# A change to a kernel

A Trainium2 kernel in raw Bass. Each change is traced through the code before it is run; then its result is given, and at the end why.

## The inputs

From the reference program:

~~~python
kernel_name = 'mk_adaln_ffn_d2_seqx_r8_8e58f4'
~~~

The reference program's inputs, by name, type and shape:

~~~text
x: float32 [4, 256, 256]
cond_2048: float32 [4, 256]
L0_cond_W_emb: float32 [256, 512]
L0_cond_b_emb: float32 [512]
L0_cond_g_norm: float32 [256]
L0_cond_W_qkv: float32 [256, 768]
L0_cond_g_q: float32 [16]
L0_cond_g_k: float32 [16]
L0_cond_W_out: float32 [256, 256]
L0_ffn_w1: float32 [1024, 256]
L0_ffn_b1: float32 [1024]
L0_ffn_w2: float32 [256, 1024]
L0_ffn_b2: float32 [256]
L1_cond_rms_weight: float32 [256]
L1_cond_Wk: float32 [256, 256]
L1_cond_Wo: float32 [256, 256]
L1_cond_ln_gamma: float32 [256]
L1_cond_ln_beta: float32 [256]
L1_ffn_W_syn: float32 [1024, 256]
L1_ffn_b_syn: float32 [1024]
L1_ffn_W_out: float32 [256, 1024]
L1_ffn_b_out: float32 [256]
L1_ffn_gamma: float32 [256]
L1_ffn_beta: float32 [256]
~~~

## The kernel

This version passes the check below. Parts that the changes do not touch are left out, as marked.

~~~python
from contextlib import ExitStack
import concourse.bass as bass
from concourse import mybir
F32 = mybir.dt.float32
BF16 = mybir.dt.bfloat16
FP16 = mybir.dt.float16
I32 = mybir.dt.int32
ALU = mybir.AluOpType
ACT = mybir.ActivationFunctionType
AX = mybir.AxisListType
P = 128
B, S, D = 4, 256, 256
T = B * S // P
TPB = S // P
KD = D // P
HEADS = 16
DH = D // HEADS
PAIRS = HEADS // 2
HID = 1024
FT = HID // P
BLK = 8
BLK_TOKENS = S // BLK
TOPK = max(1, int(HID * (1.0 - 0.9)))
ROUND = 1.5 * 2.0 ** 23
QMAX = 127.0
QK_SCALE = 8.0
COLS = {}
ROWS = {}
def _lay(table, names):
    at = 0
    for name, n in names:
        table[name] = (at, at + n)
        at += n
    return at
NCOLS = _lay(COLS, [("cond", KD * B), ("b_emb", 2 * KD), ("g_norm", KD), ("b1", FT), ("ln_gamma", KD),
                    ("ln_beta", KD)])
NROWS = _lay(ROWS, [("g_q", DH), ("g_k", DH), ("b2", D), ("b_out", D), ("gamma", D), ("beta", D),
                    ("ln_gamma", D), ("ln_beta", D), ("rms_w", D), ("query", D), ("b_syn", HID)])
NEWTON = (1.0, 0.8, 0.6, 0.4)
AIM = TOPK - 4.5
START = 1.2816 / 0.3989 / HID
STEP = 1.0 / 0.3989 / HID / (HID * 0.1755)
FLAT_ROUNDS = -(-TOPK // 8)
def build(nc, x, cols, rows, w_emb, w_qkv, w_out, w1, w2, wk_t, wo_t, wsyn_t, wout_t, out):
    ctx = ExitStack()
    with ctx:
        def sb(name, shape, dt=F32):
            return ctx.enter_context(nc.sbuf_tensor(name, shape, dt))
        def sem(name):
            return ctx.enter_context(nc.semaphore(name))
        pairs = [ctx.enter_context(nc.psum_tensor(f"banks{2 * i}{2 * i + 1}", [P, 1024], F32)) for i in range(4)]
        def bank(i):
            return pairs[i // 2][:, (i % 2) * 512:(i % 2) * 512 + 512]
        def projection(b):
            return (bank(4), bank(5), bank(7), bank(7)[:, D:2 * D])[b][:, 0:D]
        ident = sb("ident", [P, P])
        ident_h = sb("ident_h", [P, P], FP16)
        ones = sb("ones", [P, P])
        neg_half = sb("neg_half", [P, TPB])
        eps_x = sb("eps_x", [P, 1])
        eps_qk = sb("eps_qk", [P, 1])
        round_col = sb("round_col", [P, 1])
        block_of = sb("block_of", [P, P // BLK_TOKENS])
        rank8 = sb("rank8", [P, 8])
        ones8 = sb("ones8", [P, 8])
        newton_c = sb("newton_c", [P, len(NEWTON)])
        sel3 = sb("sel3", [96, P], BF16)
        col = sb("col", [P, NCOLS])
        row = sb("row", [P, NROWS])
        def c(name):
            return col[:, COLS[name][0]:COLS[name][1]]
        def r(name):
            return row[:, ROWS[name][0]:ROWS[name][1]]
        wemb = sb("wemb", [P, KD, 2 * D])
        wqkv = sb("wqkv", [P, KD, 3 * D])
        wout = sb("wout", [P, KD, D])
        w1s = sb("w1s", [P, FT, D])
        w2s = sb("w2s", [P, KD, HID])
        w1q = sb("w1q", [P, FT, D], FP16)
# ... lines 80 to 84 left out
        wsyn = sb("wsyn", [P, KD, HID])
        wfin = sb("wfin", [P, FT, D])
        tsyn = sb("tsyn", [P, KD, HID], FP16)
        tfin = wfin
        bsyn3 = w2s[0:96, 0, 0:HID // 2].bitcast(BF16)
        xs = sb("xs", [P, T, D])
        xr = sb("xr", [P, T, D])
        xnT = sb("xnT", [P, KD, B * S])
        early = sb("early", [P, 4, 2 * 2 * D])
# ... lines 94 to 108 left out
        hq = early[:, :, :].rearrange("p a n -> p (a n)").bitcast(FP16).rearrange("p (f n) -> p f n", f=FT)
        x1 = xs
        xb2 = sb("xb2", [P, T, D])
        x1b = wsyn[:, :, :].rearrange("p k n -> p (k n)").rearrange("p (t d) -> p t d", t=T)
# ... lines 113 to 178 left out
        att = sb("att", [P, KD, B])
        st1 = sb("st1", [P, T, 6])
        mv1 = sb("mv1", [P, T, 2])
        ve1 = sb("ve1", [P, T])
        rs1 = sb("rs1", [P, T])
# ... lines 184 to 192 left out
        j8 = sb("j8", [P, 8])
        j8b = sb("j8b", [P, 8])
        thresh = sb("thresh", [P, T])
        found = sb("found", [P, T])
        worst = sb("worst", [1, B])
        flag = sb("flag", [1, B], I32)
        st2 = sb("st2", [P, T, 6])
        mv2 = sb("mv2", [P, T, 2])
        ve2 = sb("ve2", [P, T])
        rs2 = sb("rs2", [P, T])
        ne2 = sb("ne2", [P, T])
        ld_x = [sem(f"ld_x{b}") for b in range(B)]
        (ld_col, ld_gain, ld_row, ld_emb, ld_qkv, ld_out, ld_w1, ld_w2, ld_wk, ld_wo, ld_syn, ld_fin) = [
            sem("ld_" + n) for n in "col gain row emb qkv out w1 w2 wk wo syn fin".split()]
        consts = sem("consts")
        casts = sem("casts")
        pool_step = sem("pool_step")
        dve_step = sem("dve_step")
        x_squared = sem("x_squared")
        x_rms = sem("x_rms")
        x_rstd = sem("x_rstd")
        x_scaled = sem("x_scaled")
        xT_ready = sem("xT_ready")
        xT_moved = sem("xT_moved")
        cond_ready = sem("cond_ready")
        mod_ready = sem("mod_ready")
        qk_ready = sem("qk_ready")
        v_ready = sem("v_ready")
        v_moved = sem("v_moved")
        qk_squared = sem("qk_squared")
        qk_summed = sem("qk_summed")
        qk_rms = sem("qk_rms")
        qk_rstd = sem("qk_rstd")
        qk_normed = sem("qk_normed")
        gg_ready = sem("gg_ready")
# ... lines 228 to 294 left out
        pr_ready = sem("pr_ready")
        ln_stats = sem("ln_stats")
        ln_rstd = sem("ln_rstd")
        xhat_ready = sem("xhat_ready")
# ... lines 299 to 306 left out
        z_ready = sem("z_ready")
        z_relu = sem("z_relu")
        guess = [sem(f"guess{i}") for i in range(len(NEWTON) + 1)]
        counted = [sem(f"counted{i}") for i in range(len(NEWTON))]
# ... lines 311 to 321 left out
        fin_ready = sem("fin_ready")
        stored = [sem("stored0"), sem("stored1")]
        N_CONST = 5
        POOL_F = (2, 6)
        ACT_F = (1, 3, 5, 7)
        steps = {"pool": 0, "dve": 0}
        def chain(eng, which, s, ins):
            steps[which] += 1
            ins.then_inc(s, 1)
            eng.wait_ge(s, steps[which])
        block = ctx.enter_context(nc.Block())
        @block.sync
        def _(sp):
# ... lines 335 to 343 left out
            for dst, src, s in ((w1s, w1, ld_w1), (wout, w_out, ld_out), (w2s, w2, ld_w2), (wsyn, wsyn_t, ld_syn),
                                (wfin, wout_t, ld_fin), (wk, wk_t, ld_wk), (wo, wo_t, ld_wo)):
                sp.dma_start(dst[:, :, :], src.rearrange("(k p) n -> p k n", p=P)).then_inc(s, 16)
            for t in range(T):
# ... lines 348 to 352 left out
        def _(pool):
            def step(ins):
                chain(pool, "pool", pool_step, ins)
            def rstd(out_, mean_sq, sums, scale, eps):
                step(pool.tensor_scalar(mean_sq, sums, scale, eps, ALU.mult, ALU.add))
                return pool.tensor_tensor(out_, mean_sq, neg_half[0:out_.shape[0], 0:out_.shape[1]], ALU.pow)
# ... lines 359 to 361 left out
            pool.memset(neg_half[:, :], -0.5)
            pool.memset(eps_x[:, :], 1e-6)
            pool.memset(eps_qk[:, :], 1e-6 / QK_SCALE ** 2)
            pool.memset(ones[:, :], 1.0).then_inc(consts, 1)
# ... lines 366 to 425 left out
            for t in range(0, T, 2):
                pool.wait_ge(f2_scaled, t + 1)
                pool.tensor_tensor(x1[:, t, :], xr[:, t, :], xb2[:, t, :], ALU.add).then_inc(x1_even, 1)
            pool.wait_ge(keys_sq, 1)
            rstd(rk[:, :], kms[:, :], kss[:, :], 1.0 / D, 1e-6).then_inc(keys_rstd, 1)
            for t in range(T):
                pool.tensor_tensor(x1b[:, t, :], x1[:, t, :], r("beta"), ALU.add).then_inc(x1b_ready, 1)
            def x2_gain(t):
                pool.wait_ge(xhat_ready, t + 1)
                pool.tensor_tensor(xb2[:, t, :], xr[:, t, :], r("ln_gamma"), ALU.mult).then_inc(x2g_ready, 1)
            def x2_bias(t):
                pool.wait_ge(x2g_ready, t + 1)
                pool.tensor_tensor(xb2[:, t, :], xb2[:, t, :], lnbo, ALU.add).then_inc(x2b_ready, 1)
            def x2_split(b):
                pool.wait_ge(x2T_moved, KD * (b + 1))
                pool.tensor_scalar(x2h[:, :, S * b:S * b + S], x2f[:, b % 2, :, :], 1.0, 1.0, ALU.mult,
                                   ALU.mult).then_inc(x2_hi, 1)
            def ln1(b):
                pool.wait_ge(ln_stats, TPB * (b + 1))
                t = slice(TPB * b, TPB * b + TPB)
                rstd(rs1[:, t], ve1[:, t], mv1[:, t, 1], 1.0, 1e-6).then_inc(ln_rstd, 1)
            def guess0(t):
                pool.wait_ge(z_relu, t + 1)
                pool.tensor_scalar(nt[:, t, 0:1], zsum[:, t:t + 1], -START, 0.0, ALU.mult, ALU.add).then_inc(guess[0], 1)
                step(pool.tensor_scalar(na[:, t, :], newton_c[:, :], zsum[:, t:t + 1], 1.0, ALU.mult, ALU.mult))
                pool.tensor_scalar(nb[:, t, :], na[:, t, :], float(HID - 2 * AIM), 0.0, ALU.mult, ALU.add)
# ... lines 452 to 462 left out
            def final_rstd(t):
                pool.wait_ge(x4_stats, t + 1)
                rstd(rs2[:, t:t + 1], ve2[:, t:t + 1], mv2[:, t, 1:2], 1.0, 1e-5).then_inc(x4_rstd, 1)
                pool.wait_ge(x4_rstd, t + 1)
                pool.tensor_scalar(ne2[:, t:t + 1], mv2[:, t, 0:1], rs2[:, t:t + 1], -1.0, ALU.mult,
                                   ALU.mult).then_inc(x4_shift, 1)
            def final_hat(t):
                pool.wait_ge(x4_shift, t + 1)
                if t >= 2:
                    pool.wait_ge(fin_ready, t - 1)
                pool.tensor_scalar(xh[:, t % 2, :], x4[:, t % 2, :], rs2[:, t:t + 1], ne2[:, t:t + 1], ALU.mult,
                                   ALU.add).then_inc(x4_hat, 1)
            def final_gain(t):
                pool.wait_ge(x4_hat, t + 1)
                pool.tensor_tensor(fin_g[:, t % 2, :], xh[:, t % 2, :], r("gamma"), ALU.mult).then_inc(x4_gained, 1)
            def final(t):
                pool.wait_ge(x4_gained, t + 1)
                if t >= 2:
                    pool.wait_ge(stored[t % 2], 16 * (t // 2))
                pool.tensor_tensor(fin[:, t % 2, :], fin_g[:, t % 2, :], x1b[:, t, :], ALU.add).then_inc(fin_ready, 1)
            pool.wait_ge(lnbo_ready, 1)
            ln1(0)
            ln1(1)
            x2_split(0)
            ln1(2)
            x2_split(1)
            ln1(3)
            guess0(0)
            guess0(1)
            for b in range(B + 2):
                one, two = TPB * b, TPB * b + 1
                done, last = TPB * (b - 2), TPB * (b - 2) - 1
                if 1 <= b < B:
                    guess0(one)
                    guess0(two)
                for i in range(len(NEWTON)):
                    if b < B:
                        newton(i, one)
                    if 1 <= b <= B and i < TPB:
                        x2_gain(TPB * (b - 1) + i)
                    if b == 0 and i < 2:
                        x2_split(2 + i)
                    if b >= 3 and i == 2:
                        final_rstd(last)
                    if b >= 3 and i == 3:
# ... lines 508 to 525 left out
        def _(act):
            def evac_xT(b):
                act.wait_ge(xT_ready, b + 1)
                for k in range(KD):
                    nc.scalar.activation(xnT[:, k, S * b:S * b + S], bank(0)[:, S * k:S * k + S], ACT.Identity,
                                         bias=mod_b[:, k, b:b + 1], scale=mod_a[:, k, b:b + 1]).then_inc(xT_moved, 1)
            def rms_x(b):
                act.wait_ge(ld_x[b], 16)
                for t in range(TPB * b, TPB * b + TPB):
                    nc.scalar.activation(early[:, t // 4, D * (t % 4):D * (t % 4) + D], xs[:, t, :], ACT.Square,
                                         accum_out=ssx[:, t:t + 1]).then_inc(x_squared, 1)
                act.wait_ge(x_squared, TPB * (b + 1))
                t = slice(TPB * b, TPB * b + TPB)
                nc.scalar.activation(msx[:, t], ssx[:, t], ACT.Sqrt, bias=eps_x[:, 0:1],
                                     scale=1.0 / D).then_inc(x_rms, 1)
            def rms_qk(t):
                act.wait_ge(qk_summed, t + 1)
                nc.scalar.activation(msq[:, t % 2, :], ssq[:, t % 2, :], ACT.Sqrt, bias=eps_qk[:, 0:1],
                                     scale=1.0 / (DH * QK_SCALE ** 2)).then_inc(qk_rms, 1)
            act.wait_ge(consts, 2)
            for b in range(B):
                rms_x(b)
            act.wait_ge(mod_ready, 1)
            evac_xT(0)
            def exponentiate(u):
                act.wait_ge(s_ready, u + 1)
                if u >= 4:
                    act.wait_ge(pv_done, (u - 4) // 2 + 1)
                nc.scalar.activation(probs[:, u % 4, :], pairs[u % 2][:, :], ACT.Exp, bias=nbound[:, 0:1],
                                     scale=DH ** -0.5 / QK_SCALE ** 2).then_inc(exp_done, 1)
            for t in range(T + 3):
                i = t % 2
                if t == T + 1:
                    act.wait_ge(gg_ready, 2)
                    exponentiate(0)
                if 3 <= t:
                    act.wait_ge(kT_ready, t - 2)
                    nc.scalar.activation(kT[:, :, P * (t - 3):P * (t - 2)],
# ... lines 564 to 571 left out
                    nc.scalar.activation(vaug[:, t, :, 0:DH],
                                         bank(3 + i)[:, 0:D].rearrange("p (h d) -> p h d", h=HEADS),
                                         ACT.Copy).then_inc(v_moved, 1)
                if 1 <= t <= T:
                    j = (t - 1) % 2
                    act.wait_ge(qk_normed, t)
                    if t >= 3:
                        act.wait_ge(qT_ready, t - 2)
                    nc.scalar.activation(qst[:, j, :, 0:2, :],
                                         qkn[:, j, 0, :].rearrange("p (h d) -> p h d", h=HEADS).unsqueeze(2)
                                         .broadcast_to([P, HEADS, 2, DH]), ACT.Copy).then_inc(q_hi, 1)
                if t < T:
                    rms_qk(t)
                    if i == 0 and t // TPB + 1 < B:
                        evac_xT(t // TPB + 1)
            for u in range(1, B * PAIRS):
                exponentiate(u)
            act.wait_ge(sx_ready, 1)
            nc.scalar.activation(tmp[:, :], yT[:, 1, :], ACT.Identity, bias=round_col[:, 0:1],
                                 scale=sx_inv[:, 0:1]).then_inc(y_scaled, 1)
            act.wait_ge(ld_col, 16)
            for f in range(FT):
                act.wait_ge(f1_ready, f + 1)
                nc.scalar.activation(hid[:, f, :], pairs[f % 2][:, :], ACT.Gelu,
                                     bias=col[:, COLS["b1"][0] + f:COLS["b1"][0] + f + 1],
                                     scale=sc1[:, f:f + 1]).then_inc(gelu_done, 1)
            act.wait_ge(sx_ready, 2)
            act.wait_ge(gelu_done, FT)
            for f in ACT_F:
                nc.scalar.activation(hid[:, f, :], hid[:, f, :], ACT.Identity, bias=round_col[:, 0:1],
                                     scale=sx_inv[:, 1:2]).then_inc(h_scaled, 1)
            act.wait_ge(keys_moved, 1)
            nc.scalar.activation(keys_j, keys, ACT.Square, accum_out=kss[:, :]).then_inc(keys_sq, 1)
            act.wait_ge(score_dif, 1)
            nc.scalar.activation(sexp[:, :, :], sdif[:, :, :], ACT.Exp).then_inc(score_exp, 1)
            def evac_x2T(b):
                act.wait_ge(x2T_ready, b + 1)
                if b >= 2:
                    act.wait_ge(x2_lo, b - 1)
                for k in range(KD):
                    nc.scalar.activation(x2f[:, b % 2, k, :], bank(6)[:, S * k:S * k + S], ACT.Identity,
                                         bias=col[:, COLS["ln_beta"][0] + k:COLS["ln_beta"][0] + k + 1],
                                         scale=col[:, COLS["ln_gamma"][0] + k:COLS["ln_gamma"][0] + k + 1]
                                         ).then_inc(x2T_moved, 1)
            counts = []
            def relu(t):
                act.wait_ge(z_ready, t + 1)
                if t >= 4:
                    act.wait_ge(hid_ready, t - 3)
                nc.scalar.activation(zp[:, t % 4, :], pairs[t % 2][:, :], ACT.Relu,
                                     accum_out=zsum[:, t:t + 1]).then_inc(z_relu, 1)
            def count(i, t):
                act.wait_ge(guess[i], t + 1)
                if len(counts) >= 2:
                    act.wait_ge(*counts[-2])
                counts.append((counted[i], t + 1))
                nc.scalar.activation(junk[len(counts) % 2], zp[:, t % 4, :], ACT.Sign, bias=nt[:, t, i:i + 1],
                                     accum_out=signs[:, t, i:i + 1]).then_inc(counted[i], 1)
            def move_hT(t):
                act.wait_ge(hT_ready, t + 1)
                if t >= 2:
                    act.wait_ge(out_ready, t - 1)
                nc.scalar.activation(hT[:, t % 2, :], pairs[2][:, :], ACT.Copy).then_inc(hT_moved, 1)
# ... lines 635 to 653 left out
        def _(dve):
            def step(ins):
                chain(dve, "dve", dve_step, ins)
            dve.wait_ge(consts, 1)
            dve.tensor_copy(ident_h[:, :], ident[:, :]).then_inc(casts, 1)
            for b in range(B):
# ... lines 660 to 662 left out
                for t in range(TPB * b, TPB * b + TPB):
                    dve.tensor_scalar(xr[:, t, :], xs[:, t, :], rx[:, t:t + 1], None, ALU.mult).then_inc(x_scaled, 1)
                if b == 0:
                    dve.wait_ge(ld_col, 16)
# ... lines 667 to 680 left out
            def move_qT(t):
                dve.wait_ge(qT_ready, t + 1)
                dve.tensor_copy(qT[:, :, P * t:P * t + P],
                                bank(5).bitcast(FP16).rearrange("p (a n) -> p a n", a=PAIRS)).then_inc(qT_moved, 1)
            def split_low(t):
                i = t % 2
                dve.wait_ge(q_hi, t + 1)
                dve.tensor_tensor(qst[:, i, :, 2:4, :],
                                  qkn[:, i, 0, :].rearrange("p (h d) -> p h d", h=HEADS).unsqueeze(2)
                                  .broadcast_to([P, HEADS, 2, DH]), qst[:, i, :, 0:2, :], ALU.subtract).then_inc(q_lo, 1)
# ... lines 691 to 713 left out
            def scales(w, ld, s, s_inv, ready):
                dve.wait_ge(ld, 16)
                step(dve.tensor_reduce(s[:, :], w[:, :, :], AX.X, ALU.max, apply_absolute_value=True))
                step(dve.tensor_scalar(s[:, :], s[:, :], 1.0 / QMAX, 1e-8, ALU.mult, ALU.max))
                dve.reciprocal(s_inv[:, :], s[:, :]).then_inc(ready, 1)
            def quantise(w, q, scaled):
                dve.wait_ge(scaled, 1)
                dve.tensor_scalar(q[:, :, :], w[:, :, :], ROUND, -ROUND, ALU.add, ALU.add).then_inc(w_quant, 1)
            def weight_sum(i, w, ld):
                dve.wait_ge(ld, 16)
                dve.tensor_reduce(wsum[:, i:i + 1], w[:, :, :], AX.XY, ALU.add,
                                  apply_absolute_value=True).then_inc(w_summed, 1)
            def ternary_scales():
                dve.wait_ge(w_total, 1)
                step(dve.tensor_scalar(wsc[:, :], wtot[:, :], 1.0 / (HID * D), None, ALU.mult))
                step(dve.tensor_scalar(th[:, :], wsc[:, :], 1e-8, 0.5, ALU.add, ALU.mult))
                step(dve.tensor_scalar(nth[:, :], th[:, :], -1.0, None, ALU.mult))
                step(dve.tensor_scalar(ssyn[:, :], wsc[:, 0:1], 1e-30, None, ALU.max))
                dve.reciprocal(ssyn_inv[:, :], ssyn[:, :]).then_inc(syn_inv, 1)
                dve.tensor_tensor(sfin[:, :], ssyn[:, :], wsc[:, 1:2], ALU.mult)
            def ternary_low(w, i):
                if i == 1:
                    dve.wait_ge(tern_ready, 1)
                dve.tensor_scalar(minus, w[:, :, :].rearrange("p a n -> p (a n)"), nth[:, i:i + 1], None,
                                  ALU.is_lt).then_inc(tern_low, 1)
            def ternary(w, q, i):
                flat_w = w[:, :, :].rearrange("p a n -> p (a n)")
                flat_q = q[:, :, :].rearrange("p a n -> p (a n)")
                dve.wait_ge(tern_low, i + 1)
                dve.scalar_tensor_tensor(out=flat_q, in0=flat_w, scalar=th[:, i:i + 1], in1=minus, op0=ALU.is_gt,
                                         op1=ALU.subtract).then_inc(tern_ready, 1)
            def out_weights():
                dve.wait_ge(ld_out, 16)
                for k in range(KD):
                    ins = dve.tensor_tensor(wout[:, k, P * k:P * k + P], wout[:, k, P * k:P * k + P], ident[:, :], ALU.add)
                ins.then_inc(wout_ready, 1)
            def move_o(q):
                dve.wait_ge(pv_done, 2 * q + 2)
                if q >= 2:
                    dve.wait_ge(ot_ready, TPB * (q // 2))
                dve.tensor_copy(oT[:, q % 2, :], bank(4 + q % 2)).then_inc(o_moved, 1)
            def norm_o(t):
                i = t % TPB
                dve.wait_ge(ot_ready, t + 1)
                if t >= TPB:
                    dve.wait_ge(oTn_ready, t // TPB)
                view = bank(6 + i).rearrange("p (h d) -> p h d", h=HEADS)
                step(dve.reciprocal(rsum[:, i, :], view[:, :, DH]))
                dve.tensor_tensor(otm[:, i, :].rearrange("p (h d) -> p h d", h=HEADS), view[:, :, 0:DH],
                                  rsum[:, i, :].unsqueeze(2).broadcast_to([P, HEADS, DH]), ALU.mult).then_inc(o_normed, 1)
            def move_oTn(b):
                dve.wait_ge(oTn_ready, b + 1)
                if b >= 1:
                    dve.wait_ge(y_ready, b)
                dve.tensor_copy(oTn[:, :], bank(6)).then_inc(oTn_moved, 1)
            def move_y(b):
                dve.wait_ge(y_ready, b + 1)
                dve.tensor_reduce(ymax[:, b:b + 1], bank(7), AX.X, ALU.max, apply_absolute_value=True)
                dve.tensor_copy(yT[:, :, S * b:S * b + S],
                                bank(7).rearrange("p (m n) -> p m n", m=KD)).then_inc(y_moved, 1)
            def move_wT(i):
                dve.wait_ge(wT_ready, i + 1)
                src = bank(6).bitcast(FP16)
                if i < KD:
                    dve.tensor_copy(w1qT[:, i, :], src).then_inc(wT_moved, 1)
                else:
                    m = i - KD
                    dve.tensor_copy(w2qT[:, :, P * m:P * m + P], src.rearrange("p (f n) -> p f n", f=FT)).then_inc(wT_moved, 1)
            def scale_diagonals():
                for m in range(KD):
                    ins = dve.tensor_scalar(diag[:, m, :], ident[:, :], s2[:, m:m + 1], None, ALU.mult)
                ins.then_inc(diag_ready, 1)
            scales(w1s, ld_w1, s1, s1i, w1_inv)
            out_weights()
            scales(w2s, ld_w2, s2, s2i, w2_inv)
            move_o(0)
            scale_diagonals()
            weight_sum(0, wsyn, ld_syn)
            move_o(1)
            for b in range(B):
                norm_o(TPB * b)
                norm_o(TPB * b + 1)
                if b == 0:
                    quantise(w1s, w1q, w1_scaled)
                if b == 1:
                    weight_sum(1, wfin, ld_fin)
                if b == 2:
                    ternary_low(wsyn, 0)
                if b == 3:
                    ternary_low(wfin, 1)
                move_oTn(b)
                if b + 1 < B:
                    move_o(2 * b + 2)
                if b == 3:
                    ternary(wfin, tfin, 1)
                move_y(b)
                move_wT(b)
                if b == 0:
                    quantise(w2s, w2q, w2_scaled)
                if b == 1:
                    ternary_scales()
                if b == 2:
                    ternary(wsyn, tsyn, 0)
                if b + 1 < B:
                    move_o(2 * b + 3)
            def scale_from(src, n):
                dve.tensor_reduce(amax[:, n:n + 1], src, AX.X, ALU.max).then_inc(am_col, 1)
                dve.wait_ge(am_row, n + 1)
                dve.tensor_reduce(amax1[0:1, n:n + 1], bank(4 - 4 * n)[0:1, 0:P], AX.X, ALU.max).then_inc(am_one, 1)
                dve.wait_ge(am_all, n + 1)
                step(dve.tensor_scalar(sx[:, n:n + 1], bank(4 - 4 * n)[:, P:P + 1], 1.0 / QMAX, 1e-8, ALU.mult, ALU.max))
                return dve.reciprocal(sx_inv[:, n:n + 1], sx[:, n:n + 1])
            dve.wait_ge(y_moved, B)
            scale_from(ymax[:, :], 0).then_inc(sx_ready, 1)
            dve.wait_ge(sx_ready, 1)
            step(dve.tensor_scalar(yT[:, 0, :], yT[:, 0, :], sx_inv[:, 0:1], ROUND, ALU.mult, ALU.add))
            dve.tensor_scalar(yq[:, 0, :], yT[:, 0, :], -ROUND, None, ALU.add).then_inc(yq_ready, 1)
            dve.wait_ge(y_scaled, 1)
            dve.tensor_scalar(yq[:, 1, :], tmp[:, :], -ROUND, None, ALU.add).then_inc(yq_ready, 1)
            dve.tensor_scalar(sc1[:, :], s1[:, :], sx[:, 0:1], None, ALU.mult).then_inc(yq_ready, 1)
            dve.wait_ge(s2row_ready, 1)
            dve.tensor_copy(s2row[:, :], bank(5)[:, 0:D]).then_inc(s2row_moved, 1)
            for f in range(FT):
                dve.wait_ge(gelu_done, f + 1)
                ins = dve.tensor_reduce(gmax[:, f:f + 1], hid[:, f, :], AX.X, ALU.max, apply_absolute_value=True)
            step(ins)
            scale_from(gmax[:, :], 1).then_inc(sx_ready, 1)
            dve.wait_ge(sx_ready, 2)
            dve.wait_ge(s2row_moved, 1)
            scaled = 0
            for f in range(FT):
                if f in POOL_F:
                    continue
                if f in ACT_F:
                    scaled += 1
                    dve.wait_ge(h_scaled, scaled)
                else:
                    step(dve.tensor_scalar(hid[:, f, :], hid[:, f, :], sx_inv[:, 1:2], ROUND, ALU.mult, ALU.add))
                dve.tensor_scalar(hq[:, f, :], hid[:, f, :], -ROUND, None, ALU.add).then_inc(hq_dve, 1)
            step(dve.tensor_scalar(scale2[:, :], s2row[:, :], sx[:, 1:2], None, ALU.mult))
            for t in range(T):
                dve.wait_ge(f2_ready, t // TPB + 1)
                dve.tensor_tensor(xr[:, t, :], bank(4 + t // TPB)[:, D * (t % TPB):D * (t % TPB) + D], scale2[:, :],
                                  ALU.mult).then_inc(f2_scaled, 1)
                if t % 2:
                    dve.wait_ge(f2_scaled, t + 1)
                    dve.tensor_tensor(x1[:, t, :], xr[:, t, :], xb2[:, t, :], ALU.add).then_inc(x1_odd, 1)
            dve.wait_ge(br_ready, 1)
            dve.tensor_copy(brT[:, :, :].rearrange("p k n -> p (k n)"), bank(0)[:, 0:KD * B * BLK]).then_inc(br_moved, 1)
# ... lines 863 to 872 left out
            dve.wait_ge(score_row, 1)
            srow = bank(2)[0:1, 0:B * BLK].rearrange("p (b n) -> p b n", b=B)
            step(dve.tensor_reduce(smax[:, :], srow, AX.X, ALU.max))
            dve.tensor_tensor(sdif[:, :, :], srow, smax[:, :].unsqueeze(2).broadcast_to([1, B, BLK]),
                              ALU.subtract).then_inc(score_dif, 1)
            dve.wait_ge(score_exp, 1)
            step(dve.tensor_reduce(ssum[:, :], sexp[:, :, :], AX.X, ALU.add))
            step(dve.reciprocal(srec[:, :], ssum[:, :]))
            dve.tensor_tensor(attn[:, :, :], sexp[:, :, :], srec[:, :].unsqueeze(2).broadcast_to([1, B, BLK]),
                              ALU.mult).then_inc(attn_ready, 1)
            dve.wait_ge(attn_all, 1)
            for k in range(KD):
                ins = dve.tensor_tensor(prod[:, k, :, :].rearrange("p b n -> p (b n)"), brT[:, k, :],
                                        bank(2)[:, 64:64 + B * BLK], ALU.mult)
            step(ins)
            dve.tensor_reduce(att[:, :, :].rearrange("p k b -> p (k b)"),
                              prod[:, :, :, :].rearrange("p k b n -> p (k b) n"), AX.X, ALU.add).then_inc(att_ready, 1)
            def ln1_stats(b):
                dve.wait_ge(pr_ready, b + 1 if b < 2 else B)
                for t in range(TPB * b, TPB * b + TPB):
                    step(dve.tensor_tensor(xr[:, t, :], x1[:, t, :], projection(b), ALU.add))
                    step(dve.bn_stats(st1[:, t, :], xr[:, t, :]))
                    dve.bn_aggr(mv1[:, t, :], st1[:, t, :]).then_inc(ln_stats, 1)
            def ln1_hat(b):
                dve.wait_ge(ln_rstd, b + 1)
                for t in range(TPB * b, TPB * b + TPB):
                    dve.tensor_scalar(xr[:, t, :], xr[:, t, :], mv1[:, t, 0:1], rs1[:, t:t + 1], ALU.subtract,
                                      ALU.mult).then_inc(xhat_ready, 1)
            def x2_low(b):
                dve.wait_ge(x2_hi, b + 1)
                dve.tensor_tensor(x2l[:, :, S * b:S * b + S], x2f[:, b % 2, :, :], x2h[:, :, S * b:S * b + S],
                                  ALU.subtract).then_inc(x2_lo, 1)
            ln1_stats(0)
            ln1_hat(0)
            ln1_stats(1)
            ln1_hat(1)
            x2_low(0)
            ln1_stats(2)
            x2_low(1)
            ln1_hat(2)
            ln1_stats(3)
            ln1_hat(3)
            x2_low(2)
            x2_low(3)
            def threshold(t):
                z = zp[:, t % 4, :]
                dve.wait_ge(guess[len(NEWTON)], t + 1)
                dve.tensor_scalar(junk_v, z, tpos[:, t:t + 1], None, ALU.is_ge, ALU.add,
                                  accum_out=cnt[:, t:t + 1]).then_inc(dve_step, 1)
                step(dve.scalar_tensor_tensor(out=below, in0=z, scalar=tpos[:, t:t + 1], in1=z, op0=ALU.is_lt,
                                              op1=ALU.mult))
                steps["dve"] += 1
                dve.wait_ge(dve_step, steps["dve"])
                step(dve.max(m8[:, t, :], below))
                dve.scalar_tensor_tensor(out=j8[:, :], in0=rank8[:, :], scalar=cnt[:, t:t + 1], in1=m8[:, t, :],
                                         op0=ALU.is_equal, op1=ALU.mult, accum_out=thresh[:, t:t + 1])
                dve.scalar_tensor_tensor(out=j8b[:, :], in0=rank8[:, :], scalar=cnt[:, t:t + 1], in1=ones8[:, :],
                                         op0=ALU.is_equal, op1=ALU.mult,
# ... lines 931 to 950 left out
            def keep(t):
                z = zp[:, t % 4, :]
                if t >= 2:
                    dve.wait_ge(hT_ready, t - 1)
                dve.scalar_tensor_tensor(out=hidden[:, t % 2, :], in0=z, scalar=thresh[:, t:t + 1], in1=z,
                                         op0=ALU.is_ge, op1=ALU.mult).then_inc(hid_ready, 1)
            def last_stats(t):
                dve.wait_ge(out_ready, t + 1)
                dve.wait_ge(x2b_ready, t + 1)
                if t >= 2:
                    dve.wait_ge(fin_ready, t - 1)
                step(dve.scalar_tensor_tensor(out=x4[:, t % 2, :], in0=bank(6 + t % 2)[:, 0:D], scalar=sfin[:, 0:1],
                                              in1=xb2[:, t, :], op0=ALU.mult, op1=ALU.add))
                step(dve.bn_stats(st2[:, t, :], x4[:, t % 2, :]))
                dve.bn_aggr(mv2[:, t, :], st2[:, t, :]).then_inc(x4_stats, 1)
            for b in range(1, B + 2):
                one, two = TPB * (b - 1), TPB * (b - 1) + 1
# ... lines 968 to 980 left out
        def _(pe):
            def keep_warm(n, bk):
                for _ in range(n):
                    nc.tensor.matmul(bank(bk), ident_h[:, :], ident_h[:, :].unsqueeze(1).broadcast_to([P, 4, P]),
                                     start=True, stop=True)
            pe.wait_ge(casts, 1)
            keep_warm(16, 6)
            pe.wait_ge(ld_emb, 16)
            pe.wait_ge(ld_col, 16)
# ... lines 990 to 994 left out
            def transpose_x(b):
                pe.wait_ge(x_scaled, TPB * (b + 1))
                if b >= 1:
                    pe.wait_ge(xT_moved, KD * b)
                for k in range(KD):
                    for i in range(TPB):
                        ins = nc.tensor.transpose(bank(0)[:, S * k + P * i:S * k + P * i + P],
                                                  xr[:, TPB * b + i, P * k:P * k + P], ident[:, :])
                ins.then_inc(xT_ready, 1)
            def project(t):
# ... lines 1005 to 1070 left out
            def features_first(b):
                pe.wait_ge(o_normed, TPB * (b + 1))
                for k in range(KD):
                    for i in range(TPB):
                        ins = nc.tensor.transpose(bank(6)[:, S * k + P * i:S * k + P * i + P],
                                                  otm[:, i, P * k:P * k + P], ident[:, :])
                ins.then_inc(oTn_ready, 1)
            def project_out(b):
                pe.wait_ge(oTn_moved, b + 1)
                pe.wait_ge(wout_ready, 1)
                for m in range(KD):
                    for k in range(KD):
                        ins = nc.tensor.matmul(bank(7)[:, S * m:S * m + S], wout[:, k, P * m:P * m + P],
                                               oTn[:, S * k:S * k + S], start=(k == 0), stop=(k == KD - 1))
                ins.then_inc(y_ready, 1)
            def transpose_w(i):
                pe.wait_ge(w_quant, i // KD + 1)
                pe.wait_ge(oTn_moved, i + 1)
                dst = bank(6).bitcast(FP16)
                for f in range(FT):
                    src = w1q[:, f, P * i:P * i + P] if i < KD else w2q[:, i - KD, P * f:P * f + P]
                    ins = nc.tensor.transpose(dst[:, P * f:P * f + P], src, ident_h[:, :])
                ins.then_inc(wT_ready, 1)
# ... lines 1094 to 1096 left out
            for t in range(T):
# ... lines 1098 to 1100 left out
                if t >= 2:
                    transpose_qk(t - 2)
            keep_warm(4, 7)
            pe.wait_ge(qk_normed, T)
            pe.wait_ge(v_moved, T)
            scores(0)
            scores(1)
            transpose_qk(T - 2)
            keep_warm(4, 7)
            transpose_qk(T - 1)
            pe.wait_ge(consts, 5)
            keep_warm(4, 7)
            for u in range(2, B * PAIRS + 7):
                if u < B * PAIRS:
# ... lines 1115 to 1118 left out
                if b >= 0:
                    if d == 2:
                        tokens_first(b)
                    if d == 4:
                        if b == B - 1:
                            keep_warm(6, 0)
                        features_first(b)
                    if d == 6:
                        if b == B - 1:
                            keep_warm(6, 0)
                        project_out(b)
                        transpose_w(b)
            pe.wait_ge(diag_ready, 1)
            for m in range(KD):
                ins = nc.tensor.matmul(bank(5)[:, P * m:P * m + P], ones[:, :], diag[:, m, :], start=True, stop=True)
            ins.then_inc(s2row_ready, 1)
            def spread_max(n):
                bk = bank(4 - 4 * n)
                pe.wait_ge(am_col, n + 1)
                nc.tensor.transpose(bk[0:1, 0:P], amax[:, n:n + 1], ident[:, :]).then_inc(am_row, 1)
                pe.wait_ge(am_one, n + 1)
                nc.tensor.matmul(bk[:, P:P + 1], ones[0:1, :], amax1[0:1, n:n + 1], start=True,
                                 stop=True).then_inc(am_all, 1)
            keep_warm(12, 0)
            spread_max(0)
            keep_warm(12, 0)
            pe.wait_ge(wT_moved, 4)
            pe.wait_ge(yq_ready, 3)
            for f in range(FT):
                if f >= 2:
                    pe.wait_ge(gelu_done, f - 1)
                for n in range(2):
                    for k in range(KD):
                        ins = nc.tensor.matmul(pairs[f % 2][:, 512 * n:512 * n + 512], w1qT[:, k, P * f:P * f + P],
                                               yq[:, k, 512 * n:512 * n + 512], start=(k == 0), stop=(k == KD - 1))
                ins.then_inc(f1_ready, 1)
            pe.wait_ge(gelu_done, FT)
            keep_warm(6, 1)
            spread_max(1)
            keep_warm(6, 1)
            pe.wait_ge(s2row_moved, 1)
            of_pool = of_dve = 0
            for f in range(FT):
                if f in POOL_F:
                    of_pool += 1
                    pe.wait_ge(hq_pool, of_pool)
                else:
                    of_dve += 1
                    pe.wait_ge(hq_dve, of_dve)
                for t in range(T):
                    ins = nc.tensor.matmul(bank(4 + t // TPB)[:, D * (t % TPB):D * (t % TPB) + D],
                                           hq[:, f, P * t:P * t + P], w2qT[:, f, :],
                                           start=(f == 0 and t % TPB == 0), stop=(f == FT - 1), skip_group_check=True)
                    if f == FT - 1 and t % TPB == TPB - 1:
                        ins.then_inc(f2_ready, 1)
            for t in range(T):
                pe.wait_ge(x1_odd if t % 2 else x1_even, t // 2 + 1)
                for k in range(KD):
                    at = B * BLK * k + P // BLK_TOKENS * t
                    ins = nc.tensor.matmul(bank(0)[:, at:at + P // BLK_TOKENS], x1[:, t, P * k:P * k + P],
                                           block_of[:, :], start=True, stop=True)
            ins.then_inc(br_ready, 1)
            pe.wait_ge(br_moved, 1)
            pe.wait_ge(ld_wk, 16)
            for k in range(KD):
                ins = nc.tensor.matmul(bank(1)[0:B * BLK, 0:D], brT[:, k, :], wk[:, k, :], start=(k == 0), stop=(k == KD - 1))
            ins.then_inc(keys_ready, 1)
            pe.wait_ge(score_ready, 1)
            nc.tensor.matmul(bank(2)[0:1, 0:B * BLK], score[:, :], ident[0:B * BLK, 0:B * BLK], start=True,
                             stop=True).then_inc(score_row, 1)
            pe.wait_ge(attn_ready, 1)
            nc.tensor.matmul(bank(2)[:, 64:64 + B * BLK], ones[0:1, :], attn[:, :, :].rearrange("p b n -> p (b n)"),
                             start=True, stop=True).then_inc(attn_all, 1)
            pe.wait_ge(att_ready, 1)
            pe.wait_ge(ld_wo, 16)
            for b in range(B):
                for k in range(KD):
                    ins = nc.tensor.matmul(projection(b), att[:, k, b:b + 1].broadcast_to([P, P]),
                                           wo[:, k, :], start=(k == 0), stop=(k == KD - 1))
                ins.then_inc(pr_ready, 1)
            keep_warm(6, 0)
            def transpose_x2(b):
                pe.wait_ge(xhat_ready, TPB * (b + 1))
                if b >= 1:
                    pe.wait_ge(x2T_moved, KD * b)
                for k in range(KD):
                    for i in range(TPB):
                        ins = nc.tensor.transpose(bank(6)[:, S * k + P * i:S * k + P * i + P],
                                                  xr[:, TPB * b + i, P * k:P * k + P], ident[:, :])
                ins.then_inc(x2T_ready, 1)
            def synapse(t):
                pe.wait_ge(x2_lo, t // TPB + 1)
                if t >= 2:
                    pe.wait_ge(z_relu, t - 1)
                for n in range(2):
                    cols_ = slice(512 * n, 512 * n + 512)
                    nc.tensor.matmul(pairs[t % 2][:, cols_], sel3[:, :], bsyn3[:, cols_], start=True, stop=False)
                    for k in range(KD):
                        for part in (x2h, x2l):
                            ins = nc.tensor.matmul(pairs[t % 2][:, cols_], part[:, k, P * t:P * t + P], tsyn[:, k, cols_],
                                                   start=False, stop=(k == KD - 1 and part is x2l))
                ins.then_inc(z_ready, 1)
            def sum_found(b):
                pe.wait_ge(thresh_found, TPB * (b + 1))
                pe.wait_ge(x2T_moved, KD * B)
                if b >= 1:
                    pe.wait_ge(x4_stats, TPB * (b - 1) + 1)
                nc.tensor.matmul(bank(6)[0:1, TPB * b:TPB * b + TPB], ones[:, 0:1], found[:, TPB * b:TPB * b + TPB],
                                 start=True, stop=True).then_inc(found_sum, 1)
            def transpose_hidden(t):
                pe.wait_ge(hid_ready, t + 1)
                if t == 0:
                    pe.wait_ge(ln_stats, T)
                else:
                    pe.wait_ge(hT_moved, t)
                for f in range(FT):
                    ins = nc.tensor.transpose(pairs[2][:, P * f:P * f + P], hidden[:, t % 2, P * f:P * f + P], ident[:, :])
                ins.then_inc(hT_ready, 1)
            def last_product(t):
                pe.wait_ge(hT_moved, t + 1)
                if t >= 2:
                    pe.wait_ge(x4_stats, t - 1)
                for f in range(FT):
                    ins = nc.tensor.matmul(bank(6 + t % 2)[:, 0:D], hT[:, t % 2, P * f:P * f + P], tfin[:, f, :],
                                           start=(f == 0), stop=(f == FT - 1))
                ins.then_inc(out_ready, 1)
            pe.wait_ge(tern_ready, 2)
            pe.wait_ge(bsyn_ready, 1)
            transpose_x2(0)
            keep_warm(6, 0)
            transpose_x2(1)
            keep_warm(6, 0)
            synapse(0)
            synapse(1)
            transpose_x2(2)
            transpose_x2(3)
            for b in range(B + 2):
                one, two = TPB * (b - 2), TPB * (b - 2) + 1
                if b >= 2:
                    transpose_hidden(one)
                if b + 1 < B:
                    synapse(TPB * (b + 1))
                if b >= 2:
                    transpose_hidden(two)
                    last_product(one)
                    last_product(two)
                if 1 <= b <= B:
                    sum_found(b - 1)
                if b + 1 < B:
                    synapse(TPB * (b + 1) + 1)
def kernel(**inputs):
    import numpy as _np
    import concourse.bacc as _bacc
    from concourse import mybir as _mybir
    from concourse.bass_utils import run_bass_kernel_spmd as _run
    a = {k: _np.asarray(v) for k, v in inputs.items()}
    def by_column(v):
        return v.reshape(-1, P).T
    cond_t = a["cond_2048"].T.reshape(KD, P, B).transpose(1, 0, 2).reshape(P, KD * B)
    cols = _np.concatenate([cond_t, by_column(a["L0_cond_b_emb"]), by_column(a["L0_cond_g_norm"]),
                            by_column(a["L0_ffn_b1"]), by_column(a["L1_cond_ln_gamma"]),
                            by_column(a["L1_cond_ln_beta"])], axis=1)
    rows = _np.concatenate([a["L0_cond_g_q"], a["L0_cond_g_k"], a["L0_ffn_b2"], a["L1_ffn_b_out"], a["L1_ffn_gamma"],
                            a["L1_ffn_beta"], a["L1_cond_ln_gamma"], a["L1_cond_ln_beta"], a["L1_cond_rms_weight"],
                            a["cond_2048"][1], a["L1_ffn_b_syn"]])[None, :]
    feed = {
        "x": a["x"].reshape(B * S, D), "cols": cols, "rows": rows, "w_emb": a["L0_cond_W_emb"],
        "w_qkv": a["L0_cond_W_qkv"], "w_out": a["L0_cond_W_out"], "w1": a["L0_ffn_w1"], "w2": a["L0_ffn_w2"],
        "wk_t": a["L1_cond_Wk"].T, "wo_t": a["L1_cond_Wo"].T, "wsyn_t": a["L1_ffn_W_syn"].T,
        "wout_t": a["L1_ffn_W_out"].T,
    }
    nc = _bacc.Bacc("TRN2", target_bir_lowering=False, num_devices=1)
    arrays, args = {}, []
    for name, v in feed.items():
        v = _np.ascontiguousarray(v)
        arrays[f"in_{name}"] = v
        args.append(nc.dram_tensor(f"in_{name}", v.shape, _mybir.dt.from_np(v.dtype), kind="ExternalInput").ap())
    args.append(nc.dram_tensor("out_x", (B * S, D), F32, kind="ExternalOutput").ap())
    build(nc, *args)
    res = _run(nc, [arrays], core_ids=[0])
    return res.results[0]["out_x"].reshape(B, S, D)
~~~

## The check

Each version is built for the chip and then run in the instruction-level simulator with its race detector on. The run must end, and the outputs must be finite and agree with the reference within bounds. A version can fail by a data race, a semaphore race, a deadlock, NaN or inf, wrong values, a read of memory that it has not written, or a refusal by the build. The simulator fills memory that was never written with NaN and refuses most reads of bytes that still belong to an earlier tile. The race detector takes semaphore waits and drains, with what follows from them, as order. Queue order serves between TensorE's matmuls and transposes, except in the row-tile case below; on another engine it does not order a compute instruction's write after an earlier compute instruction's read, whatever the distance. It also counts as data races, when nothing orders them, two engines on one PSUM bank and 32-partition quadrant, reads included; two matmuls from different row tiles of one tiling mode into one bank and quadrant; and two Pool instructions in which different Q7 cores both read or both write the same 16 partitions, the cores being counted from each operand's start partition. A wait on an engine's compute instruction covers its earlier compute instructions. Most reads of SBUF or PSUM bytes last written under another tensor's name are refused, padding included.

## Change 1, to the kernel above

~~~diff
--- before.py
+++ after.py
@@ -59,6 +59,7 @@
         neg_half = sb("neg_half", [P, TPB])
         eps_x = sb("eps_x", [P, 1])
         eps_qk = sb("eps_qk", [P, 1])
+        table_in = sb("table_in", [P, 1])
         round_col = sb("round_col", [P, 1])
         block_of = sb("block_of", [P, P // BLK_TOKENS])
         rank8 = sb("rank8", [P, 8])
@@ -207,6 +208,7 @@
         consts = sem("consts")
         casts = sem("casts")
         pool_step = sem("pool_step")
+        act_step = sem("act_step")
         dve_step = sem("dve_step")
         x_squared = sem("x_squared")
         x_rms = sem("x_rms")
@@ -486,8 +488,8 @@
             x2_split(0)
             ln1(2)
             x2_split(1)
+            guess0(0)
             ln1(3)
-            guess0(0)
             guess0(1)
             for b in range(B + 2):
                 one, two = TPB * b, TPB * b + 1
@@ -542,7 +544,10 @@
                 act.wait_ge(qk_summed, t + 1)
                 nc.scalar.activation(msq[:, t % 2, :], ssq[:, t % 2, :], ACT.Sqrt, bias=eps_qk[:, 0:1],
                                      scale=1.0 / (DH * QK_SCALE ** 2)).then_inc(qk_rms, 1)
+            def load_table(function):
+                nc.scalar.activation(table_in[:, :], eps_x[:, :], function).then_inc(act_step, 1)
             act.wait_ge(consts, 2)
+            load_table(ACT.Sqrt)
             for b in range(B):
                 rms_x(b)
             act.wait_ge(mod_ready, 1)
@@ -586,6 +591,8 @@
                         evac_xT(t // TPB + 1)
             for u in range(1, B * PAIRS):
                 exponentiate(u)
+            act.wait_ge(act_step, 1)
+            load_table(ACT.Gelu)
             act.wait_ge(sx_ready, 1)
             nc.scalar.activation(tmp[:, :], yT[:, 1, :], ACT.Identity, bias=round_col[:, 0:1],
                                  scale=sx_inv[:, 0:1]).then_inc(y_scaled, 1)
@@ -600,6 +607,8 @@
             for f in ACT_F:
                 nc.scalar.activation(hid[:, f, :], hid[:, f, :], ACT.Identity, bias=round_col[:, 0:1],
                                      scale=sx_inv[:, 1:2]).then_inc(h_scaled, 1)
+            act.wait_ge(act_step, 2)
+            load_table(ACT.Exp)
             act.wait_ge(keys_moved, 1)
             nc.scalar.activation(keys_j, keys, ACT.Square, accum_out=kss[:, :]).then_inc(keys_sq, 1)
             act.wait_ge(score_dif, 1)
@@ -799,13 +808,11 @@
                     weight_sum(1, wfin, ld_fin)
                 if b == 2:
                     ternary_low(wsyn, 0)
-                if b == 3:
-                    ternary_low(wfin, 1)
                 move_oTn(b)
                 if b + 1 < B:
                     move_o(2 * b + 2)
                 if b == 3:
-                    ternary(wfin, tfin, 1)
+                    ternary_low(wfin, 1)
                 move_y(b)
                 move_wT(b)
                 if b == 0:
@@ -833,6 +840,7 @@
             dve.tensor_scalar(sc1[:, :], s1[:, :], sx[:, 0:1], None, ALU.mult).then_inc(yq_ready, 1)
             dve.wait_ge(s2row_ready, 1)
             dve.tensor_copy(s2row[:, :], bank(5)[:, 0:D]).then_inc(s2row_moved, 1)
+            ternary(wfin, tfin, 1)
             for f in range(FT):
                 dve.wait_ge(gelu_done, f + 1)
                 ins = dve.tensor_reduce(gmax[:, f:f + 1], hid[:, f, :], AX.X, ALU.max, apply_absolute_value=True)
@@ -887,12 +895,12 @@
             step(ins)
             dve.tensor_reduce(att[:, :, :].rearrange("p k b -> p (k b)"),
                               prod[:, :, :, :].rearrange("p k b n -> p (k b) n"), AX.X, ALU.add).then_inc(att_ready, 1)
-            def ln1_stats(b):
+            def ln1_stats(t):
+                b = t // TPB
                 dve.wait_ge(pr_ready, b + 1 if b < 2 else B)
-                for t in range(TPB * b, TPB * b + TPB):
-                    step(dve.tensor_tensor(xr[:, t, :], x1[:, t, :], projection(b), ALU.add))
-                    step(dve.bn_stats(st1[:, t, :], xr[:, t, :]))
-                    dve.bn_aggr(mv1[:, t, :], st1[:, t, :]).then_inc(ln_stats, 1)
+                step(dve.tensor_tensor(xr[:, t, :], x1[:, t, :], projection(b), ALU.add))
+                step(dve.bn_stats(st1[:, t, :], xr[:, t, :]))
+                dve.bn_aggr(mv1[:, t, :], st1[:, t, :]).then_inc(ln_stats, 1)
             def ln1_hat(b):
                 dve.wait_ge(ln_rstd, b + 1)
                 for t in range(TPB * b, TPB * b + TPB):
@@ -903,14 +911,18 @@
                 dve.tensor_tensor(x2l[:, :, S * b:S * b + S], x2f[:, b % 2, :, :], x2h[:, :, S * b:S * b + S],
                                   ALU.subtract).then_inc(x2_lo, 1)
             ln1_stats(0)
+            ln1_stats(1)
+            ln1_stats(2)
             ln1_hat(0)
-            ln1_stats(1)
+            ln1_stats(3)
+            ln1_stats(4)
             ln1_hat(1)
             x2_low(0)
-            ln1_stats(2)
+            ln1_stats(5)
+            ln1_stats(6)
             x2_low(1)
             ln1_hat(2)
-            ln1_stats(3)
+            ln1_stats(7)
             ln1_hat(3)
             x2_low(2)
             x2_low(3)
@@ -1139,9 +1151,9 @@
                 pe.wait_ge(am_one, n + 1)
                 nc.tensor.matmul(bk[:, P:P + 1], ones[0:1, :], amax1[0:1, n:n + 1], start=True,
                                  stop=True).then_inc(am_all, 1)
-            keep_warm(12, 0)
+            keep_warm(3, 0)
             spread_max(0)
-            keep_warm(12, 0)
+            keep_warm(10, 0)
             pe.wait_ge(wT_moved, 4)
             pe.wait_ge(yq_ready, 3)
             for f in range(FT):
@@ -1173,22 +1185,27 @@
                         ins.then_inc(f2_ready, 1)
             for t in range(T):
                 pe.wait_ge(x1_odd if t % 2 else x1_even, t // 2 + 1)
+                keep_warm(1, 1)
                 for k in range(KD):
                     at = B * BLK * k + P // BLK_TOKENS * t
                     ins = nc.tensor.matmul(bank(0)[:, at:at + P // BLK_TOKENS], x1[:, t, P * k:P * k + P],
                                            block_of[:, :], start=True, stop=True)
             ins.then_inc(br_ready, 1)
+            keep_warm(2, 3)
             pe.wait_ge(br_moved, 1)
             pe.wait_ge(ld_wk, 16)
             for k in range(KD):
                 ins = nc.tensor.matmul(bank(1)[0:B * BLK, 0:D], brT[:, k, :], wk[:, k, :], start=(k == 0), stop=(k == KD - 1))
             ins.then_inc(keys_ready, 1)
+            keep_warm(8, 3)
             pe.wait_ge(score_ready, 1)
             nc.tensor.matmul(bank(2)[0:1, 0:B * BLK], score[:, :], ident[0:B * BLK, 0:B * BLK], start=True,
                              stop=True).then_inc(score_row, 1)
+            keep_warm(6, 3)
             pe.wait_ge(attn_ready, 1)
             nc.tensor.matmul(bank(2)[:, 64:64 + B * BLK], ones[0:1, :], attn[:, :, :].rearrange("p b n -> p (b n)"),
                              start=True, stop=True).then_inc(attn_all, 1)
+            keep_warm(3, 3)
             pe.wait_ge(att_ready, 1)
             pe.wait_ge(ld_wo, 16)
             for b in range(B):
@@ -1196,7 +1213,7 @@
                     ins = nc.tensor.matmul(projection(b), att[:, k, b:b + 1].broadcast_to([P, P]),
                                            wo[:, k, :], start=(k == 0), stop=(k == KD - 1))
                 ins.then_inc(pr_ready, 1)
-            keep_warm(6, 0)
+            keep_warm(8, 3)
             def transpose_x2(b):
                 pe.wait_ge(xhat_ready, TPB * (b + 1))
                 if b >= 1:
@@ -1245,9 +1262,8 @@
             pe.wait_ge(tern_ready, 2)
             pe.wait_ge(bsyn_ready, 1)
             transpose_x2(0)
-            keep_warm(6, 0)
+            keep_warm(6, 3)
             transpose_x2(1)
-            keep_warm(6, 0)
             synapse(0)
             synapse(1)
             transpose_x2(2)
@@ -1262,10 +1278,17 @@
                     transpose_hidden(two)
                     last_product(one)
                     last_product(two)
+                if b < 2:
+                    synapse(TPB * (b + 1) + 1)
+                    keep_warm(10, 7)
+                if b == B:
+                    keep_warm(8, 7)
                 if 1 <= b <= B:
                     sum_found(b - 1)
-                if b + 1 < B:
+                if 2 <= b < B - 1:
                     synapse(TPB * (b + 1) + 1)
+                if b == B:
+                    keep_warm(8, 7)
 def kernel(**inputs):
     import numpy as _np
     import concourse.bacc as _bacc
~~~

### Trace

1. The hunks in order.
 - New SBUF `table_in` [P,1] and semaphore `act_step`.
 - Pool: `guess0(0)` moves before `ln1(3)`.
 - Act: `load_table` writes `table_in` from `eps_x` at three places (Sqrt, Gelu, Exp).
 - DVE: `ternary_low(wfin, 1)` moves after `move_oTn(3)`; `ternary(wfin, tfin, 1)` moves after the `s2row` copy.
 - DVE: `ln1_stats` becomes per tile, in a new interleave.
 - PE: `keep_warm` counts and banks change (0, 1, 3, 7); some `synapse` calls move ahead of `sum_found`.

2. `load_table`. It reads `eps_x`, Pool's third memset, while `consts` is incremented by `ones` and others. Act waits `consts` >= 2 and `rms_x` already reads `eps_x` under that wait, so a wait on a later Pool instruction covers it. The output `table_in` is [P,1] F32. WAW: each later call is preceded by `act.wait_ge(act_step, 1)` or `2`, the exact prior total. The default bias of `activation` is 0; the existing `ACT.Exp` on `sdif` uses the same form. No race remains here.

3. Pool order. `guess0(0)` waits `z_relu` >= 1 before `ln1(3)`. Does `z_relu` 1 depend on `ln1(3)`? relu(0) needs `z_ready` 1, from synapse(0), which waits `x2_lo` >= 1. PE reaches synapse(0) after transpose_x2(0) and (1), needing `xhat_ready` 4, from `ln1_hat(1)`, needing `ln_rstd` 2, given by `ln1(1)`. `x2_low(0)` needs `x2_hi` 1, from `x2_split(0)`, before `guess0(0)`.
 Act's printed lines do not show where relu(0) stands among evac_x2T calls (lines 635-653 left out). If Act runs evac_x2T(2) or (3) before relu(0), then `x2T_ready` 4 needs `xhat_ready` 8, which needs `ln1(3)`: a cycle. Whether it does is decided by Act's order. PE issues synapse(0), synapse(1), transpose_x2(2), (3) in that order, so Act most naturally follows evac 0, evac 1, relu 0, relu 1, evac 2, evac 3. In the old order `guess0(0)` came after `ln1(3)` anyway, so the printed code does not settle this.

4. `guess0` touches `nt`, `zsum`, `na`, `nb`; `ln1(3)` touches `rs1`, `ve1`, `mv1`: disjoint. The `step` chain counts on Pool are assigned at issue order, so they remain consistent.

5. `ln1_stats(t)`. For DVE order: stats 0,1,2, hat 0, stats 3,4, hat 1, low 0, stats 5,6, low 1, hat 2, stats 7, hat 3. `ln_rstd` 1 needs `ln_stats` 2, met. hat(1) needs `ln_rstd` 2, `ln_stats` 4, met after stats(3). hat(2) needs `ln_stats` 6, met by stats(5). hat(3) needs 8, met.
 `x2_low(1)` needs `x2_hi` 2, hence evac(1), `xhat_ready` 4: met. Pool must run `ln1(2)` between; its wait of 6 comes after stats(5), which waits on `x2_low(0)`, which needs `x2_split(0)`, before `ln1(2)`. Good.
 `x2_split(1)` sits after `ln1(2)`. `ln1(2)` needs stats 6, issued before `x2_low(1)`. Good. With `guess0(0)`: it needs synapse(0), hence `x2_lo` 1, given. hat(3) waits `ln_rstd` 4, after `guess0(0)`. No loop from printed lines.

6. PSUM banks in `ln1_stats`: `projection` uses bank 4, 5, 7, 7. For b=1, t=2 and 3, wait `pr_ready` 2. For b=0, 1: bank 4 and 5 are read while PE writes bank 7. For t>=4, `pr_ready` 4. Does any new keep_warm touch bank 7 before the `projection(2)`/(3) reads end? `keep_warm(10, 7)` comes at b=0 in the final PE loop. The contents of bank 7 are projections of b=2 and 3, read by ln1_stats(4..7). PE before that point: transpose_x2(2) and (3), where (3) waits `xhat_ready` 8. `xhat_ready` 8 is after all stats on DVE, and a wait on the engine's instruction covers earlier ones. So bank 7 is free at b=0.

7. `keep_warm(10, 7)` at b=0,1; bank 7 is next written by last_product(1) at b=2. `keep_warm(8, 7)` at b==B=4, twice. At b=4: last_product(4) then (5), writing bank 6 and bank 7. last_product(5) increments `out_ready` to 6, and DVE `last_stats(5)` reads `bank(7)[:, 0:D]` after `out_ready` >= 6. Then PE issues `keep_warm(8, 7)`, which writes all 512 columns of bank 7 with start=True.
 Check the indices: `one, two = TPB*(b-2), TPB*(b-2)+1`; at b=4, one=4, two=5. Bank for t=5 is `bank(6 + 5 % 2)` = bank(7), columns 0:D. keep_warm's output is `bank(bk)` whole, rhs [P,4,P] = 512 columns, so columns 0:256 are overwritten.

8. Is anything ordering the read first? Between last_product(5) and the first `keep_warm(8, 7)` stand no waits. The keep_warm has none itself. Nothing holds PE until `x4_stats` 6. So the matmuls overwrite the product before or while DVE reads: `ident_h.T @ ident_h` is the identity repeated, in place of the product. In the second `keep_warm(8, 7)`, `sum_found(3)` waits `thresh_found` 8 and `x4_stats` >= 5, which does not cover last_stats(5) (count 6) either.
 Could DVE be done by then? `out_ready` 6 is incremented by the last matmul of last_product(5), and the read must follow it, while PE proceeds immediately. Bank 7 is thus written by PE and read by VectorE unordered: a data race under the detector, certain on every schedule.

9. Remaining places. At b=0, 1, synapse(3) and (5) before `sum_found(0)`: synapse(3) waits `z_relu` 2, synapse(5) waits `z_relu` 4; relu(1) and relu(3), which raise these, wait for no `hid_ready` (only t >= 4 does), so no loop shows in printed lines.
 keep_warm(…, 3) in the score chain: bank 3 is last read by the Gelu of f=7 (`pairs[1]`), and PE waited `gelu_done` FT. `keep_warm(6, 3)` and transposes precede synapse(1), the first new user of pairs[1]; fine.
 `ternary(wfin, tfin, 1)` waits `tern_low` 2. `ternary_low(wfin,1)` waits `tern_ready` 1, given by `ternary(wsyn, tsyn, 0)` at b=2. `minus` aliasing lies in left-out lines; `tfin` is `wfin` in place, written elementwise as before. Whether `minus` overlaps `yq`, `yT`, `tmp` or `hid` cannot be read from the printed lines.

10. Weighing. The bank 7 overwrite in steps 7 and 8 rests on printed lines alone and holds on every schedule. The values could also come out wrong, but the race detector meets the unordered pair first. The possible cycle in step 3 and the `minus` alias rest on unseen lines and rank below. The forecast is a data race on bank 7 between `keep_warm(8, 7)` at b = 4 and `last_stats(5)`.

Verdict before the run: it fails with a data race (chance of passing: 4 in 100).

### Result

The version failed with a data race.

~~~text
PsumBankConflict: PSUM bank conflict (core 0): DVE READ(banks67) and the earlier PE WRITE(banks67) both use PSUM bank 7, partitions 0-31, and nothing orders them: the earlier instruction is PE instruction #1004 and engine DVE is only synchronized with PE instructions through #996.
Prior Instruction I-3118 :  PE Matmult out=[dt.float32@banks67_set+512:[[1024, 128], [1, 512]]] in=[dt.float16@ident_h_set:[[128, 128], [0, 4], [1, 128]], dt.float16@ident_h_set:[[128, 128], [1, 128]]] start_tensor_calc=True stop_tensor_calc=True tile_size=(128, 128) tile_position=(0, 0) 
Current Instruction I-1786 : DVE TensorScalarPtr wait:S[fin_ready]>=4 out=[dt.float32@late_set+1280:[[2048, 128], [1, 256]]] in=[dt.float32@banks67_set+512:[[1024, 128], [1, 256]], dt.float32@sfin_set:[[1, 128], [1, 1]], dt.float32@xb2_set+1280:[[2048, 128], [1, 256]]] op0=AluOpType.mult reverse0=False op1=AluOpType.add reverse1=False apply_transpose=False is_tensor_scalar_addr=False is_scalar_tensor_tensor=True is_tensor_tensor_scan=False negate_second_output=False  update:S[dve_step]++1
~~~

## Trying a fix

Step 8 found it: PE #1004 is the eighth matmul of the second `keep_warm(8, 7)`, #996 is `sum_found(3)`, and the DVE read is `last_stats(5)`. Both calls need a free bank; bank 4 qualifies, since `last_product(5)` waited `hT_moved` 6. Waiting for `x4_stats` 6 before the second call would idle PE.

~~~diff
--- before.py
+++ after.py
@@ -1283,5 +1283,5 @@
                     keep_warm(10, 7)
                 if b == B:
-                    keep_warm(8, 7)
+                    keep_warm(8, 4)
                 if 1 <= b <= B:
                     sum_found(b - 1)
@@ -1289,5 +1289,5 @@
                     synapse(TPB * (b + 1) + 1)
                 if b == B:
-                    keep_warm(8, 7)
+                    keep_warm(8, 4)
 def kernel(**inputs):
     import numpy as _np
~~~

At b = 4 every `move_hT` read of `pairs[2]` up to t = 5 is covered by `hT_moved` 6, and `transpose_hidden(6)` rewrites bank 4 later in PE's own queue. No count or wait changes. The two `keep_warm(10, 7)` calls stand after `xhat_ready` 8 and before any `last_product`, so they may stay. The remaining risk is a second fault in the last tiles or wrong values through the `minus` alias in left-out lines; the run reached a late point without either showing. Chance of passing: 91 in 100.

The patched version passed the check.

The run confirms that bank 4 takes the filler of both calls, and the patch cures the fault: the product in bank 7 stays whole until `last_stats(5)` has read it. It adds no wait and gives up no part of the change. The two bank edits were not run one at a time, the claim that waiting for `x4_stats` "would idle PE" was not tested, and the patched version was not run on a chip.

## Why change 1 failed

The rule is that two engines on one PSUM bank and quadrant need an order between them, reads included; it comes from the check and the Trainium skill's PSUM page. Before the change no filler followed `last_product(5)` on bank 7. The next write there was `last_product(7)`, which waits for `x4_stats` 6, raised behind the read of `last_stats(5)`.

A chip would be harmed: the PSUM page says such a collision raises an error and returns wrong data, and even without overlap in time the identity can replace the product before the read (not run).

The trace in hindsight. The forecast of the trace was right, and steps 7 and 8 decide it. One clause of step 3 is false: `evac_x2T(2)` before `relu(0)` would make no cycle through `ln1(3)`, since it needs only `x2T_ready` 3, hence `xhat_ready` 6 and `ln1(2)`, which Pool runs before `guess0(0)`; only `evac_x2T(3)` needs `ln1(3)`. The verdict does not rest on it. In step 8, `sum_found(3)` does wait for `x4_stats` 5, short of the 6 that `last_stats(5)` gives; whether its wait for `thresh_found` 8 covers that read rests on left-out DVE lines. The doubts of step 3 (a cycle through `guess0(0)`) and step 9 (the `minus` alias) rested on left-out lines; the patched version keeps both moves, so neither fails this check. Steps 6 and 7 cleared the filler on bank 7 at b = 0 and b = 1, which the patched version keeps unchanged.

To carry over. When filler matmuls are added after a product, check that the filler's whole-bank output does not hit a bank whose result another engine has yet to read, and find the wait that covers that exact tile's read.
